# A change to a kernel

A Trainium2 kernel in raw Bass. Each change is traced through the code before it is run; then its result is given, and at the end why.

## The inputs

From the reference program:

~~~python
kernel_name = 'mk_seq_postln_d1_jaxref_r4_32d902'
_drawn_inputs = setup_inputs
def setup_inputs(seed: int=0):
    np.random.seed(seed)
    _w = jnp.asarray
    def _L0_attn_setup():
        import jax, jax.numpy as jnp
        import numpy as np
        B, N, D_IN, D_OUT, HEADS = (4, 1024, 256, 256, 16)
        D_HEAD = D_OUT // HEADS
        key = jax.random.key(seed)
        ks = jax.random.split(key, 5)
        x = jax.random.normal(ks[0], (B, N, D_IN), dtype=jnp.float32)
        s_in = 1.0 / np.sqrt(D_IN)
        s_out = 1.0 / np.sqrt(D_OUT)
        Wq = jax.random.normal(ks[1], (D_IN, D_OUT), dtype=jnp.float32) * s_in
        Wk = jax.random.normal(ks[2], (D_IN, D_OUT), dtype=jnp.float32) * s_in
        Wv = jax.random.normal(ks[3], (D_IN, D_OUT), dtype=jnp.float32) * s_in
        Wo = jax.random.normal(ks[4], (D_OUT, D_OUT), dtype=jnp.float32) * s_out
        bo = jnp.zeros((D_OUT,), dtype=jnp.float32)
        return {'x': x, 'Wq': Wq, 'Wk': Wk, 'Wv': Wv, 'Wo': Wo, 'bo': bo}
    _L0_attn_in = _L0_attn_setup()
    def _L0_ffn_setup():
        import jax, jax.numpy as jnp
        import numpy as np
        TOP_K = 2
        CAP_FACTOR = 1.25
        def _gelu(x):
            return 0.5 * x * (1.0 + jnp.tanh(jnp.sqrt(2.0 / jnp.pi) * (x + 0.044715 * x ** 3)))
        key = jax.random.key(seed)
        ks = jax.random.split(key, 6)
        B, S, D, F, E = (4, 512, 256, 1024, 8)
        return {'hidden_states': jax.random.normal(ks[0], (B, S, D), dtype=jnp.float32), 'wr': jax.random.normal(ks[1], (E, D), dtype=jnp.float32) * 0.02, 'w1': jax.random.normal(ks[2], (E, D, F), dtype=jnp.float32) * 0.02, 'b1': jnp.zeros((E, F), dtype=jnp.float32), 'w2': jax.random.normal(ks[3], (E, F, D), dtype=jnp.float32) * 0.02, 'b2': jnp.zeros((E, D), dtype=jnp.float32)}
    _L0_ffn_in = _L0_ffn_setup()
    _d = {'L0_attn_x': _L0_attn_in['x'], 'L0_attn_Wq': _L0_attn_in['Wq'], 'L0_attn_Wk': _L0_attn_in['Wk'], 'L0_attn_Wv': _L0_attn_in['Wv'], 'L0_attn_Wo': _L0_attn_in['Wo'], 'L0_attn_bo': _L0_attn_in['bo'], 'L0_ffn_wr': _L0_ffn_in['wr'], 'L0_ffn_w1': _L0_ffn_in['w1'], 'L0_ffn_b1': _L0_ffn_in['b1'], 'L0_ffn_w2': _L0_ffn_in['w2'], 'L0_ffn_b2': _L0_ffn_in['b2']}
    _x0 = _d['L0_attn_x']
    _d['L0_attn_x'] = jax.random.normal(jax.random.fold_in(jax.random.key(seed), 1), (16, 1024, 256), dtype=_x0.dtype)
    del _x0
    return _d
def setup_inputs(seed=0):
    import zlib
    import numpy as np
    out = dict(_drawn_inputs(seed))
    spreads = {'L0_attn_bo': (0.0, 0.1), 'L0_ffn_b1': (0.0, 0.306), 'L0_ffn_b2': (0.0, 0.1)}
    factors = {'L0_attn_Wq': 8.0, 'L0_attn_Wk': 8.0, 'L0_attn_Wv': 8.0, 'L0_attn_Wo': 8.0}
    for name, (base, spread) in spreads.items():
        noise = np.random.default_rng([zlib.crc32(name.encode()), seed]).standard_normal(out[name].shape)
        drawn = base * np.exp(spread * noise) if base else spread * noise
        out[name] = jnp.asarray(drawn.astype(out[name].dtype))
    for name, factor in factors.items():
        out[name] = (out[name] * factor).astype(out[name].dtype)
    return out
~~~

## The kernel

This version passes the check below. Parts that the changes do not touch are left out, as marked.

~~~python
import numpy as np
import concourse.bass as bass
from concourse import mybir
from contextlib import ExitStack
def build(nc, x, x_t, wq, wk, wv_t, wo, wo_t, bo, bo_t, wr_t, w1, b1_t, w2, b2, out):
    F = mybir.dt.float32
    R = mybir.dt.float32r
    I = mybir.dt.int32
    ALU = mybir.AluOpType
    ACT = mybir.ActivationFunctionType
    X = mybir.AxisListType.X
    NB, N, D = x.shape
    E, _, FF = w1.shape
    P = 128
    T = NB * N
    TILES = N // P
    PAIRS = TILES // 2
    DK = D // P
    FT = FF // P
    CAP = max(8, int(T * 2 // E * 1.25))
    SLOTS = E * CAP
    TCOLS = SLOTS // P
    BLK = 256
    UNITS = 4
    BT = BLK // P
# ... lines 26 to 28 left out
    EPS = 1e-5
    DROPPED = float(2 ** 23)
    assert FT == 2 * UNITS and CAP % BLK == 0 and NB % 2 == 0 and E % 2 == 0 and TILES == 8 and DK == 2 and FT == 8
# ... lines 32 to 41 stand in the diff
    with outer:
        def sem(name):
            return outer.enter_context(nc.semaphore(name))
        def sems(name, n):
            return [sem(f"{name}{i}") for i in range(n)]
        apart = sem("apart")
        def wait_apart(eng, which, value):
            eng.wait_ge(which, value)
            eng.sem_inc(apart, 1)
        def keep(name, shape, dt=F):
            return outer.enter_context(nc.sbuf_tensor(name, shape, dt))
# ... lines 53 to 67 left out
        with ExitStack() as phase:
            def sb(name, shape, dt=F):
                return phase.enter_context(nc.sbuf_tensor(name, shape, dt))
            def ps(name, shape):
                return phase.enter_context(nc.psum_tensor(name, shape, F))
            DX = D + E
# ... lines 74 to 94 left out
            zk, zq = sb("zk", [P, 2, DK]), sb("zq", [P, 2, TILES])
            rzk, rzq = sb("rzk", [P, DK]), sb("rzq", [P, TILES])
# ... lines 97 to 102 stand in the diff
            second = sb("second", [P, TILES, E])
            eq = sb("eq", [P, TILES, E])
            score = sb("score", [P, TILES, E])
            pick = sb("pick", [P, 2, TILES, E])
# ... lines 107 to 113 left out
            late = sb("late", [P, TILES, E])
            slot_f, slot_i = sb("slot_f", [P, 2, TILES]), sb("slot_i", [P, 2, TILES], I)
            slot_p, slot_c = sb("slot_p", [P, 2, TILES], I), sb("slot_c", [P, 2, TILES], I)
            gap, gap_exp = sb("gap", [P, TILES]), sb("gap_exp", [P, TILES])
            gate_sum = sb("gate_sum", [P, TILES])
# ... lines 119 to 128 stand in the diff
            early_in = x1_sb[1][:, :, :].rearrange("p t d -> p (t d)")
            wv_in = late_in[:, 0:DK * D].rearrange("p (k d) -> p k d", k=DK)
# ... lines 131 to 148 left out
            pads_made, pads_stored = sem("pads_made"), sem("pads_stored")
# ... lines 150 to 156 left out
            g_hi_done, g_lo_done = sem("g_hi_done"), sem("g_lo_done")
            m_ready, m_raw_done, m_hi_done, m_lo_done = sem("m_ready"), sem("m_raw_done"), sem("m_hi_done"), sem("m_lo_done")
            o_ready, r_done, stats_done, mean_done = sem("o_ready"), sem("r_done"), sem("stats_done"), sem("mean_done")
            norm_step, norm_ready = sem("norm_step"), sem("norm_ready")
            x1_done, x1_stored = sem("x1_done"), sems("x1_stored", 2)
            mask_ready, rank_ready = sem("mask_ready"), sem("rank_ready")
# ... lines 163 to 168 stand in the diff
            def batches(eng, body, peeled=1):
                for pair in range(peeled):
                    for u in range(2):
                        body(pair, u, pair == 0 and u == 0, False)
                with eng.Fori(peeled, NB // 2 - 1) as pair:
                    for u in range(2):
                        body(pair, u, False, False)
                for u in range(2):
                    body(NB // 2 - 1, u, False, u == 1)
            block_a = phase.enter_context(nc.Block())
            @block_a.sync
            def _(sp):
# ... lines 181 to 199 left out
                sp.wait_ge(xt_lo_done, 2)
# ... lines 201 to 234 stand in the diff
                count = [0]
                def made(ins):
                    count[0] += 1
                    ins.then_inc(const_step, 1)
                    pool.wait_ge(const_step, count[0])
# ... lines 240 to 252 left out
                made(nc.gpsimd.tensor_copy(slot_base[:, :], ints[:, 1, :]))
                made(nc.gpsimd.tensor_copy(slot_next[:, :], slot_base[:, :]))
                made(nc.gpsimd.tensor_scalar(slot_end[:, :], slot_base[:, :], float(CAP), None, ALU.add))
# ... lines 256 to 262 stand in the diff
                    wait_apart(pool, mean_done, b + 1)
                    nc.gpsimd.tensor_scalar(rstd[:, :], mean_var[:, :, 1], EPS, None, ALU.add).then_inc(norm_step, 1)
                    pool.wait_ge(norm_step, 3 * b + 1)
                    nc.gpsimd.tensor_tensor(rstd[:, :], rstd[:, :], minus_half[:, :], ALU.pow).then_inc(norm_step, 1)
                    pool.wait_ge(norm_step, 3 * b + 2)
# ... lines 268 to 273 stand in the diff
                        for c in range(2):
                            pool.indirect_dma_start(
# ... lines 276 to 289 stand in the diff
            @block_a.scalar
            def _(act):
                def split_xt_hi(b, u, first=False):
# ... lines 293 to 300 left out
                def q_softmax(b, u, j, x_free=None):
# ... lines 302 to 307 left out
                    nc.scalar.activation(x_raw[u][:, 2 * j:2 * j + 2, D:DX], q_ps[:, :, D:DX], ACT.Copy).then_inc(lx_done, 1)
                def normalize(b, u, half):
                    if half == 0:
                        act.wait_ge(norm_ready, b + 1)
                    for t in range(half * TILES // 2, (half + 1) * TILES // 2):
                        ins = nc.scalar.activation(x1_sb[u][:, t, 0:D], x1_sb[u][:, t, 0:D], ACT.Identity,
# ... lines 314 to 319 stand in the diff
                split_xt_hi(0, 0, True)
# ... lines 321 to 332 left out
                def body(pair, u, first, last):
# ... lines 334 to 360 left out
                        split_xt_hi(b + 2, u)
# ... lines 362 to 367 stand in the diff
                    if not first:
                        act.wait_ge(m_ready, b)
                    nc.scalar.activation(g_hi[:, :, :], g_sum, ACT.Copy).then_inc(g_hi_done, 1)
# ... lines 371 to 385 left out
                    if not first:
# ... lines 387 to 396 stand in the diff
                V = nc.vector
# ... lines 398 to 438 left out
                for i in range(DK):
# ... lines 440 to 446 stand in the diff
                        ins.then_inc(route_step, 1)
                        state["k"] += 1
                        dve.wait_ge(route_step, ROUTE_STEPS * b + state["k"])
# ... lines 450 to 474 left out
                    def address(pair, scattered):
                        both = slot[:, :, :].rearrange("p (a t) e -> p a t e", a=1).broadcast_to([P, 2, TILES, E])
                        step(V.tensor_tensor(pick[:, :, :, :], pick[:, :, :, :], both, ALU.mult))
                        step(V.tensor_reduce(slot_f[:, :, :], pick[:, :, :, :], X, ALU.add))
                        step(V.tensor_copy(slot_i[:, :, :], slot_f[:, :, :]))
# ... lines 480 to 491 stand in the diff
                        V.tensor_tensor(gate[:, 1, :], gap_exp[:, :], gate[:, 0, :], ALU.mult).then_inc(slots_ready, 1)
                        assert state["k"] == ROUTE_STEPS, state["k"]
                    return choose, scale_gap, ranked, place, address, gates
                def split_weights_lo(half):
                    part = slice(half * W1, (half + 1) * W1)
                    dve.wait_ge(w_hi_done, half + 1)
                    V.tensor_tensor(w_lo[0][:, part], w_raw[:, part], w_hi[0][:, part].bitcast(F), ALU.subtract).then_inc(w_split, 1)
# ... lines 499 to 504 stand in the diff
                    ins.then_inc(mean_done, 1)
                def body(pair, u, first, last):
# ... lines 507 to 550 left out
                    def qt(j):
                        dve.wait_ge(qt_hi_done, PAIRS * b + j + 1)
                        V.tensor_tensor(qt_lo[:, j % 2, :], t_ps[:, j % 2, :], qt_hi[:, j % 2, :].bitcast(F),
                                        ALU.subtract).then_inc(qt_lo_done, 1)
                    def residual(j):
# ... lines 556 to 562 stand in the diff
                                                   ALU.mult, ALU.add).then_inc(r_done, 1)
# ... lines 564 to 770 left out
        with ExitStack() as phase:
            def sb(name, shape, dt=F):
                return phase.enter_context(nc.sbuf_tensor(name, shape, dt))
            def ps(name, shape):
# ... lines 775 to 785 stand in the diff
            h_lo = sb("h_lo", [P, UNITS, 2 * BLK], R)
# ... lines 787 to 798 stand in the diff
            y_raw_done, y_done, b2_loaded = sem("y_raw_done"), sem("y_done"), sem("b2_loaded")
            block_b = phase.enter_context(nc.Block())
            def blocks_of(eng, e):
                return (eng.value_load(plan[0:1, bass.ds(e, 1)], min_val=4, max_val=BLOCKS),
# ... lines 803 to 815 stand in the diff
                sp.dma_start(table_in[:, :, :].rearrange("p c w -> p (c w)"), table_rows).then_inc(table_loaded, 16)
                sp.dma_start(b2_sb[:, :], b2.rearrange("(a e) d -> a (e d)", a=1).broadcast_to([P, E * D])).then_inc(b2_loaded, 16)
                with sp.Fori(0, E - 1) as e:
                    sp.wait_ge(w_split, 2 + 8 * 2 * e)
                    load_expert(sp, e + 1)
            @block_b.gpsimd
            def _(pool):
# ... lines 823 to 880 stand in the diff
                        for i in range(2):
                            half = h_ps[:, g, i * BLK:(i + 1) * BLK]
                            nc.scalar.activation(half, half, ACT.Gelu_apprx_tanh,
                                                 bias=b1_sb[:, bass.ds(e * FT + 2 * g + i, 1)]).then_inc(gelu_done, 1)
# ... lines 885 to 924 stand in the diff
                                    ALU.add).then_inc(y_raw_done, 1)
# ... lines 926 to 941 stand in the diff
                    pe.wait_ge(gathered, 16 * BT * (n + 1))
# ... lines 943 to 950 left out
                def body(n, e, eu):
# ... lines 952 to 985 left out
                    down(1)
# ... lines 987 to 1066 stand in the diff
    from concourse.bass_utils import run_bass_kernel_spmd
    x = np.ascontiguousarray(L0_attn_x)
    NB, N, D = x.shape
    P, TILES = 128, N // 128
    E, FF = L0_ffn_b1.shape
# ... lines 1072 to 1088 left out
~~~

## The check

Each version is built for the chip and then run in the instruction-level simulator with its race detector on. The run must end, and the outputs must be finite and agree with the reference within bounds. A version can fail by a data race, a semaphore race, a deadlock, NaN or inf, wrong values, a read of memory that it has not written, or a refusal by the build. The simulator fills memory that was never written with NaN and refuses most reads of bytes that still belong to an earlier tile. The race detector takes semaphore waits and drains, with what follows from them, as order. Queue order serves between TensorE's matmuls and transposes, except in the row-tile case below; on another engine it does not order a compute instruction's write after an earlier compute instruction's read, whatever the distance. It also counts as data races, when nothing orders them, two engines on one PSUM bank and 32-partition quadrant, reads included; two matmuls from different row tiles of one tiling mode into one bank and quadrant; and two Pool instructions in which different Q7 cores both read or both write the same 16 partitions, the cores being counted from each operand's start partition. A wait on an engine's compute instruction covers its earlier compute instructions. Most reads of SBUF or PSUM bytes last written under another tensor's name are refused, padding included.

## Change 1, to the kernel above

~~~diff
--- before.py
+++ after.py
@@ -32,10 +32,10 @@
     x_rows = x.rearrange("b (p t) d -> b p (t d)", t=TILES)
     xt_rows = x_t.rearrange("b (k p) n -> b p k n", p=P)
     x1_dram = nc.dram_tensor("x1_rows", (T + BLK, D), F, kind="Internal").ap()
-    acc_dram = nc.dram_tensor("sum_rows", (T + BLK, D), F, kind="Internal").ap()
-    table_dram = nc.dram_tensor("slot_table", (SLOTS, 2), I, kind="Internal").ap()
+    EW = 4
+    table_dram = nc.dram_tensor("slot_table", (SLOTS, EW), I, kind="Internal").ap()
     x1_store = x1_dram[0:T, :].rearrange("(b p t) d -> b p (t d)", p=P, t=TILES)
-    acc_store = acc_dram[0:T, :].rearrange("(b p t) d -> b p (t d)", p=P, t=TILES)
+    out_dram = out.rearrange("b n d -> (b n) d")
     out_store = out.rearrange("b (p t) d -> b p (t d)", t=TILES)
     table_rows = table_dram.rearrange("(p c) w -> p (c w)", p=P)
     outer = ExitStack()
@@ -97,6 +97,8 @@
             stats = sb("stats", [P, TILES, 6])
             mean_var = sb("mean_var", [P, TILES, 2])
             rstd, nshift = sb("rstd", [P, TILES]), sb("nshift", [P, TILES])
+            again = [sb(f"again{i}", [P, TILES]) for i in range(2)]
+            alone = sb("alone", [P, TILES, D])
             minus_half = sb("minus_half", [P, TILES])
             tri_f, ones_f = sb("tri_f", [P, P]), sb("ones_f", [P, P])
             ident_r, tri_r, ones_r = sb("ident_r", [P, P], R), sb("tri_r", [P, P], R), sb("ones_r", [P, P], R)
@@ -119,10 +121,11 @@
             order_w = sb("order_w", [P, E])
             ints = sb("ints", [P, 2, E], I)
             where = [sb(f"where{i}", [P, 2, TILES], I) for i in range(2)]
-            entry = [sb(f"entry{i}", [P, 2, TILES, 2], I) for i in range(2)]
+            entry = [sb(f"entry{i}", [P, 2, TILES, EW], I) for i in range(2)]
+            leads = sb("leads", [P, 2, TILES], I)
             blocks_f = sb("blocks_f", [P, 2 * E + 1])
             counts = sb("counts", [P, E])
-            pad_entries = sb("pad_entries", [P, TCOLS, 2], I)
+            pad_entries = sb("pad_entries", [P, TCOLS, EW], I)
             zero_rows = sb("zero_rows", [P, D])
             warm = sb("warm", [P, 1])
             late_in = x1_sb[0][:, :, :].rearrange("p t d -> p (t d)")
@@ -163,6 +166,8 @@
             gap_ready, gap_exp_done = sem("gap_ready"), sem("gap_exp_done")
             route_step, slots_ready = sem("route_step"), sem("slots_ready")
             entries_written = sems("entries_written", 2)
+            again_step = sem("again_step")
+            again_done, alone_done, alone_stored = sem("again_done"), sem("alone_done"), sem("alone_stored")
             const_step = sem("const_step")
             w_hi_done = sem("w_hi_done")
             plan_step = sem("plan_step")
@@ -201,34 +206,41 @@
                 load_xt(2)
                 sp.wait_ge(pads_made, 2)
                 sp.dma_start(table_rows, pad_entries[:, :, :].rearrange("p c w -> p (c w)")).then_inc(pads_stored, 16)
-                for rows_dram in (x1_dram, acc_dram):
-                    for t in range(BT):
-                        sp.dma_start(rows_dram[T + t * P:T + (t + 1) * P, :], zero_rows[:, :]).then_inc(pads_stored, 16)
+                for t in range(BT):
+                    sp.dma_start(x1_dram[T + t * P:T + (t + 1) * P, :], zero_rows[:, :]).then_inc(pads_stored, 16)
                 load_expert(sp, 0)
                 sp.dma_start(b1_sb[:, :], b1_t).then_inc(bias_loaded, 16)
                 sp.wait_ge(xt_lo_done, 3)
                 load_xt(3)
+                def store_alone(b):
+                    sp.wait_ge(alone_done, b + 1)
+                    sp.dma_start(out_store[b], alone[:, :, :].rearrange("p t d -> p (t d)")).then_inc(alone_stored, 16)
                 def body(pair, u, x_left=True, xt_left=True):
                     b = pair * 2 + u
                     if x_left:
                         sp.wait_ge(r_done, (b + 1) * TILES)
                         load_x(b + 2, u)
+                    if not (isinstance(pair, int) and pair == 0 and u == 0):
+                        store_alone(b - 1)
                     if xt_left:
                         sp.wait_ge(xt_lo_done, b + 4)
                         load_xt(b + 4)
                     sp.wait_ge(x1_done, b + 1)
-                    for rows in (x1_store, acc_store):
-                        sp.dma_start(rows[b].rearrange("p (t d) -> p t d", d=D), x1_sb[u][:, :, 0:D]).then_inc(x1_stored[u], 16)
-                with sp.Fori(0, NB // 2 - 2) as pair:
+                    sp.dma_start(x1_store[b].rearrange("p (t d) -> p t d", d=D), x1_sb[u][:, :, 0:D]).then_inc(x1_stored[u], 16)
+                for u in range(2):
+                    body(0, u)
+                with sp.Fori(1, NB // 2 - 2) as pair:
                     for u in range(2):
                         body(pair, u)
                 for u in range(2):
                     body(NB // 2 - 2, u, xt_left=False)
                 for u in range(2):
                     body(NB // 2 - 1, u, x_left=False, xt_left=False)
+                store_alone(NB - 1)
                 for u in range(2):
-                    sp.wait_ge(x1_stored[u], 32 * (NB // 2))
-                sp.wait_ge(pads_stored, 16 * (1 + 2 * BT))
+                    sp.wait_ge(x1_stored[u], 16 * (NB // 2))
+                sp.wait_ge(alone_stored, 16 * NB)
+                sp.wait_ge(pads_stored, 16 * (1 + BT))
                 sp.wait_ge(bias_loaded, 16)
             @block_a.gpsimd
             def _(pool):
@@ -256,7 +268,9 @@
                 nc.gpsimd.memset(minus_half[:, :], -0.5).then_inc(consts_made, 1)
                 nc.gpsimd.memset(zero_rows[:, :], 0.0).then_inc(pads_made, 1)
                 made(nc.gpsimd.memset(pad_entries[:, :, :], 0))
-                nc.gpsimd.iota(pad_entries[:, :, 0].rearrange("p (a t) -> p a t", t=BT), pattern=[[0, TCOLS // BT], [P, BT]], base=T, channel_multiplier=1).then_inc(pads_made, 1)
+                for w in range(2):
+                    made(nc.gpsimd.iota(pad_entries[:, :, w].rearrange("p (a t) -> p a t", t=BT), pattern=[[0, TCOLS // BT], [P, BT]], base=T, channel_multiplier=1))
+                nc.gpsimd.memset(leads[:, :, :], 0).then_inc(pads_made, 1)
                 def norm_chain(b):
                     if not (isinstance(b, int) and b == 0):
                         pool.wait_ge(x1_done, b)
@@ -268,6 +282,16 @@
                     nc.gpsimd.tensor_tensor(nshift[:, :], mean_var[:, :, 0], rstd[:, :], ALU.mult).then_inc(norm_step, 1)
                     wait_apart(pool, norm_step, 3 * b + 3)
                     nc.gpsimd.tensor_scalar(nshift[:, :], nshift[:, :], -1.0, None, ALU.mult).then_inc(norm_ready, 1)
+                def norm_again(b, u):
+                    if not (isinstance(b, int) and b < 2):
+                        pool.wait_ge(alone_done, b - 1)
+                    nc.gpsimd.tensor_tensor(again[u][:, :], mean_var[:, :, 1], rstd[:, :], ALU.mult).then_inc(again_step, 1)
+                    pool.wait_ge(again_step, 3 * b + 1)
+                    nc.gpsimd.tensor_tensor(again[u][:, :], again[u][:, :], rstd[:, :], ALU.mult).then_inc(again_step, 1)
+                    wait_apart(pool, again_step, 3 * b + 2)
+                    nc.gpsimd.tensor_scalar(again[u][:, :], again[u][:, :], EPS, None, ALU.add).then_inc(again_step, 1)
+                    pool.wait_ge(again_step, 3 * b + 3)
+                    nc.gpsimd.tensor_tensor(again[u][:, :], again[u][:, :], minus_half[:, :], ALU.pow).then_inc(again_done, 1)
                 def scatter(b, u):
                     wait_apart(pool, slots_ready, b + 1)
                     for t in range(TILES):
@@ -276,14 +300,16 @@
                                 out=table_dram, out_offset=bass.IndirectOffsetOnAxis(ap=where[u][:, c, t:t + 1], axis=0),
                                 in_=entry[u][:, c, t, :], in_offset=None,
                                 bounds_check=SLOTS - 1, oob_is_err=False).then_inc(entries_written[u], 16)
-                pool.wait_ge(pads_stored, 16 * (1 + 2 * BT))
+                pool.wait_ge(pads_stored, 16 * (1 + BT))
                 def body(pair, u, first, last):
                     b = pair * 2 + u
                     if not first:
                         norm_chain(b - 1)
+                        norm_again(b - 1, 1 - u)
                         scatter(b - 1, 1 - u)
-                batches(pool, body)
+                batches(pool, body, peeled=2)
                 norm_chain(NB - 1)
+                norm_again(NB - 1, 1)
                 scatter(NB - 1, 1)
                 for u in range(2):
                     pool.wait_ge(entries_written[u], 16 * 2 * TILES * (NB // 2))
@@ -314,6 +340,13 @@
                                                    bias=nshift[:, t:t + 1], scale=rstd[:, t:t + 1])
                     if half:
                         ins.then_inc(x1_done, 1)
+                def renormalize(b, u):
+                    act.wait_ge(again_done, b + 1)
+                    if not (isinstance(b, int) and b == 0):
+                        act.wait_ge(alone_stored, 16 * b)
+                    for t in range(TILES):
+                        ins = nc.scalar.activation(alone[:, t, :], x1_sb[u][:, t, 0:D], ACT.Copy, scale=again[u][:, t:t + 1])
+                    ins.then_inc(alone_done, 1)
                 def gate_exp(b):
                     act.wait_ge(gap_ready, b + 1)
                     nc.scalar.activation(gap_exp[:, :], gap[:, :], ACT.Exp).then_inc(gap_exp_done, 1)
@@ -362,6 +395,8 @@
                     kt_out(3)
                     if more:
                         q_softmax(b + 1, 1 - u, 1)
+                    if not first and not (isinstance(b, int) and b == 1):
+                        renormalize(b - 2, u)
                     if not first:
                         gate_exp(b - 1)
                     act.wait_ge(kt_used, PAIRS * (b + 1))
@@ -387,10 +422,13 @@
                         normalize(b - 1, 1 - u, 1)
                     if more:
                         k_softmax(b + 1, 1 - u, 1)
-                batches(act, body)
+                batches(act, body, peeled=2)
                 gate_exp(NB - 1)
                 for half in range(2):
                     normalize(NB - 1, 1, half)
+                renormalize(NB - 2, 0)
+                act.wait_ge(x1_done, NB)
+                renormalize(NB - 1, 1)
                 nc.scalar.activation(warm[:, :], rstd[:, 0:1], ACT.Gelu_apprx_tanh)
             @block_a.vector
             def _(dve):
@@ -440,7 +478,7 @@
                     V.tensor_tensor(wvo_lo[:, i, :], m_ps[i], wvo_hi[:, i, :].bitcast(F), ALU.subtract).then_inc(wvo_split, 1)
                 over_tiles = lambda a: a.rearrange("p (a e) -> p a e", a=1).broadcast_to([P, TILES, E])
                 over_experts = lambda a: a.rearrange("p (t a) -> p t a", a=1).broadcast_to([P, TILES, E])
-                ROUTE_STEPS = 23
+                ROUTE_STEPS = 25
                 def router(b, u, state):
                     logit = x1_sb[u][:, :, D:DX]
                     def step(ins):
@@ -480,12 +518,21 @@
                         V.tensor_scalar(slot_p[:, :, :], slot_i[:, :, :], P - 1, None, ALU.bitwise_and)
                         step(V.tensor_scalar(slot_c[:, :, :], slot_i[:, :, :], P.bit_length() - 1, None,
                                              ALU.arith_shift_right))
+                        V.tensor_tensor(leads[:, 0, :], slot_i[:, 1, :], slot_i[:, 0, :], ALU.is_ge)
+                        step(V.tensor_tensor(leads[:, 1, :], slot_i[:, 0, :], slot_i[:, 1, :], ALU.is_ge))
                         if scattered:
                             dve.wait_ge(entries_written[u], 16 * 2 * TILES * pair)
-                            V.tensor_scalar(entry[u][:, :, :, 0], entry[u][:, :, :, 0], 2 * N, None, ALU.add)
+                            step(V.tensor_scalar(entry[u][:, :, :, 0], entry[u][:, :, :, 0], 2 * N, None, ALU.add))
+                        else:
+                            state["k"] += 1
+                            V.tensor_copy(late[:, 0, :], slot_f[:, 0, :]).then_inc(route_step, 1)
+                        V.scalar_tensor_tensor(entry[u][:, :, :, 1], leads[:, :, :], DROPPED, entry[u][:, :, :, 0], ALU.mult, ALU.add)
+                        for c in range(2):
+                            V.scalar_tensor_tensor(entry[u][:, c, :, 3].bitcast(F), slot_f[:, 1 - c, :], DROPPED, leads[:, c, :],
+                                                   ALU.is_ge, ALU.is_ge)
                         V.scalar_tensor_tensor(where[u][:, :, :], slot_p[:, :, :], float(TCOLS), slot_c[:, :, :], ALU.mult, ALU.add)
                     def gates():
-                        gate = entry[u][:, :, :, 1].bitcast(F)
+                        gate = entry[u][:, :, :, 2].bitcast(F)
                         dve.wait_ge(gap_exp_done, b + 1)
                         step(V.tensor_scalar(gate_sum[:, :], gap_exp[:, :], 1.0, None, ALU.add))
                         step(V.reciprocal(gate[:, 0, :], gate_sum[:, :]))
@@ -499,6 +546,8 @@
                 def statistics(b, u):
                     for t in range(TILES):
                         V.bn_stats(stats[:, t, :], x1_sb[u][:, t, 0:D]).then_inc(stats_done, 1)
+                    if not (isinstance(b, int) and b == 0):
+                        dve.wait_ge(again_done, b)
                     wait_apart(dve, stats_done, TILES * (b + 1))
                     for t in range(TILES):
                         ins = V.bn_aggr(mean_var[:, t, :], stats[:, t, :])
@@ -556,7 +605,8 @@
                         if j == 0:
                             dve.wait_ge(lx_done, PAIRS * (b + 1))
                             if not (isinstance(pair, int) and pair == 0):
-                                dve.wait_ge(x1_stored[u], 32 * pair)
+                                dve.wait_ge(x1_stored[u], 16 * pair)
+                                dve.wait_ge(alone_done, b - 1)
                         for t in (2 * j, 2 * j + 1):
                             dve.wait_ge(o_ready, TILES * b + t + 1)
                             V.scalar_tensor_tensor(x1_sb[u][:, t, :], y_at[t % 2], rzq[:, t:t + 1], x_raw[u][:, t, :],
@@ -775,11 +825,14 @@
                 return phase.enter_context(nc.psum_tensor(name, shape, F))
             w_hi[1] = sb("w_hi1", [P, 2 * DK * FF], R)
             w_lo[1] = sb("w_lo1", [P, 2 * DK * FF], R)
-            table_in = sb("table_in", [P, TCOLS, 2], I)
-            table = sb("table", [P, BT + TCOLS + BT, 2], I)
-            pick_idx = sb("pick_idx", [P, BT], I)
-            put_idx = sb("put_idx", [P, BT], I)
-            put_gate = sb("put_gate", [P, BT])
+            table_in = sb("table_in", [P, TCOLS, EW], I)
+            table = sb("table", [P, BT + TCOLS + BT, EW], I)
+            pick_idx, base_idx, put_idx = (sb(f"{n}_idx", [P, BT], I) for n in ("pick", "base", "put"))
+            put_gate, put_last, put_part = (sb(f"put_{n}", [P, BT]) for n in ("gate", "last", "part"))
+            stats = sb("stats_b", [P, BT, 6])
+            mean_var = sb("mean_var_b", [P, BT, 2])
+            rstd, mean, minus_half = sb("rstd_b", [P, BT]), sb("mean_b", [P, BT]), sb("minus_half_b", [P, BT])
+            sb("spare", [P, 16])
             rows = sb("rows", [P, BT, D])
             xt_hi, xt_lo = sb("bt_hi", [P, DK, BLK], R), sb("bt_lo", [P, DK, BLK], R)
             h_hi = sb("h_hi", [P, UNITS, 2 * BLK], R)
@@ -787,12 +840,17 @@
             b2_sb = sb("b2_sb", [P, E * D])
             y_raw = sb("y_raw", [P, BT, D])
             y = sb("y", [P, BT, D])
+            x1_next = sb("x1_next", [P, BT, D])
+            base = sb("base", [P, BT, D])
             h_ps = ps("h_ps", [P, UNITS, 2 * BLK])
             y_ps = ps("y_ps", [P, BT, D])
             t_ps = ps("tb_ps", [P, 2 * BLK])
             table_loaded, table_padded = sem("table_loaded"), sem("table_padded")
             idx_ready, gathered = sem("idx_ready"), sem("gathered")
-            put_ready, added = sem("put_ready"), sem("added")
+            put_ready, put_done = sem("put_ready"), sem("put_done")
+            next_done, base_done, base_loaded = sem("next_done"), sem("base_done"), sem("base_loaded")
+            var_done, root_done = sem("var_done"), sem("root_done")
+            sum_step, base_ready, last_ready, put_idx_ready = sem("sum_step"), sem("base_ready"), sem("last_ready"), sem("put_idx_ready")
             xt_ready, bt_hi_done, bt_lo_done = sem("xt_ready"), sem("bt_hi_done"), sem("bt_lo_done")
             h_ready, gelu_done, h_hi_done, h_lo_done, h_used = (
                 sem("h_ready"), sem("gelu_done"), sem("h_hi_done"), sem("h_lo_done"), sem("h_used"))
@@ -803,13 +861,15 @@
                         eng.value_load(plan[0:1, bass.ds(e + E, 1)], min_val=0, max_val=(E - 1) * BLOCKS))
             def all_blocks(eng):
                 return eng.value_load(plan[0:1, 2 * E:2 * E + 1], min_val=4 * E, max_val=E * BLOCKS)
-            def experts(eng, body, between=None):
+            def experts(eng, body, between=None, first_body=None):
                 with eng.Fori(0, E // 2) as half:
                     for eu in range(2):
                         if between is not None:
                             between(half, eu)
                         blocks, before = blocks_of(eng, half * 2 + eu)
-                        with eng.Fori(0, blocks) as block:
+                        if first_body is not None:
+                            first_body(before, half * 2 + eu, eu)
+                        with eng.Fori(0 if first_body is None else 1, blocks) as block:
                             body(before + block, half * 2 + eu, eu)
             @block_b.sync
             def _(sp):
@@ -823,58 +883,99 @@
                 G = nc.gpsimd
                 G.memset(table[:, 0:BT, :], 0).then_inc(table_padded, 1)
                 G.memset(table[:, BT + TCOLS:, :], 0).then_inc(table_padded, 1)
-                pool.wait_ge(table_padded, 2)
-                G.iota(table[:, 0:BT, 0], pattern=[[P, BT]], base=T, channel_multiplier=1).then_inc(table_padded, 1)
-                G.iota(table[:, BT + TCOLS:, 0].rearrange("p (a t) -> p a t", t=BT), pattern=[[0, 1], [P, BT]], base=T, channel_multiplier=1).then_inc(table_padded, 1)
-                pool.wait_ge(table_padded, 4)
+                G.memset(minus_half[:, :], -0.5).then_inc(table_padded, 1)
+                pool.wait_ge(table_padded, 3)
+                for w in range(2):
+                    G.iota(table[:, 0:BT, w], pattern=[[P, BT]], base=T, channel_multiplier=1).then_inc(table_padded, 1)
+                    G.iota(table[:, BT + TCOLS:, w].rearrange("p (a t) -> p a t", t=BT), pattern=[[0, 1], [P, BT]], base=T, channel_multiplier=1).then_inc(table_padded, 1)
+                pool.wait_ge(table_padded, 7)
                 pool.wait_ge(table_loaded, 16)
                 EC = CAP // P
                 G.tensor_copy(table[:, BT:BT + EC, :], table_in[:, 0:EC, :]).then_inc(table_padded, 1)
-                pool.wait_ge(table_padded, 5)
+                pool.wait_ge(table_padded, 8)
+                def column(n, w):
+                    return table[:, bass.ds(n * BT, BT), w]
                 def gather(n):
-                    G.tensor_copy(pick_idx[:, :], table[:, bass.ds(n * BT + BT, BT), 0]).then_inc(idx_ready, 1)
+                    G.tensor_copy(pick_idx[:, :], column(n + 1, 0)).then_inc(idx_ready, 1)
                     wait_apart(pool, idx_ready, n + 1)
                     for t in range(BT):
                         pool.indirect_dma_start(
                             out=rows[:, t, :], out_offset=None, in_=x1_dram,
                             in_offset=bass.IndirectOffsetOnAxis(ap=pick_idx[:, t:t + 1], axis=0)).then_inc(gathered, 16)
-                def put(n):
-                    pool.wait_ge(added, 16 * BT * n + 16)
-                    G.tensor_copy(put_idx[:, :], table[:, bass.ds(n * BT, BT), 0])
-                    G.tensor_copy(put_gate[:, :], table[:, bass.ds(n * BT, BT), 1].bitcast(F)).then_inc(put_ready, 1)
-                    pool.wait_ge(y_done, n + 1)
-                    wait_apart(pool, put_ready, n + 1)
+                def root(n):
+                    pool.wait_ge(var_done, n + 1)
+                    G.tensor_tensor(rstd[:, :], rstd[:, :], minus_half[:, :], ALU.pow).then_inc(root_done, 1)
+                def take_up_sums(n):
+                    pool.wait_ge(base_done, n + 1)
+                    G.tensor_copy(base_idx[:, :], column(n + 1, 1)).then_inc(base_ready, 1)
+                    wait_apart(pool, base_ready, n + 1)
                     for t in range(BT):
                         pool.indirect_dma_start(
-                            out=acc_dram, out_offset=bass.IndirectOffsetOnAxis(ap=put_idx[:, t:t + 1], axis=0),
-                            in_=y[:, t, :], in_offset=None, compute_op=ALU.add).then_inc(added, 16)
+                            out=base[:, t, :], out_offset=None, in_=out_dram,
+                            in_offset=bass.IndirectOffsetOnAxis(ap=base_idx[:, t:t + 1], axis=0),
+                            bounds_check=T - 1, oob_is_err=False).then_inc(base_loaded, 16)
+                def scalars(n):
+                    G.tensor_copy(put_gate[:, :], column(n, 2).bitcast(F))
+                    G.tensor_copy(put_last[:, :], column(n, 3).bitcast(F)).then_inc(last_ready, 1)
+                    wait_apart(pool, last_ready, n + 1)
+                    G.tensor_scalar(put_part[:, :], put_last[:, :], -1.0, 1.0, ALU.mult, ALU.add).then_inc(put_ready, 1)
+                def put(n, more=True):
+                    pool.wait_ge(put_done, 16 * BT * n + 16)
+                    G.tensor_copy(put_idx[:, :], column(n, 0)).then_inc(put_idx_ready, 1)
+                    pool.wait_ge(y_done, n + 1)
+                    if more:
+                        scalars(n + 1)
+                    wait_apart(pool, put_idx_ready, n + 1)
+                    for t in range(BT):
+                        pool.indirect_dma_start(
+                            out=out_dram, out_offset=bass.IndirectOffsetOnAxis(ap=put_idx[:, t:t + 1], axis=0),
+                            in_=y[:, t, :], in_offset=None,
+                            bounds_check=T - 1, oob_is_err=False).then_inc(put_done, 16)
                 G.tensor_copy(put_idx[:, :], table[:, 0:BT, 0]).then_inc(table_padded, 1)
                 pool.wait_ge(y_raw_done, 1)
-                wait_apart(pool, table_padded, 6)
+                wait_apart(pool, table_padded, 9)
                 pool.indirect_dma_start(
-                    out=acc_dram, out_offset=bass.IndirectOffsetOnAxis(ap=put_idx[:, 0:1], axis=0),
-                    in_=y_raw[:, 0, :], in_offset=None, compute_op=ALU.add).then_inc(added, 16)
+                    out=out_dram, out_offset=bass.IndirectOffsetOnAxis(ap=put_idx[:, 0:1], axis=0),
+                    in_=y_raw[:, 0, :], in_offset=None,
+                    bounds_check=T - 1, oob_is_err=False).then_inc(put_done, 16)
                 gather(0)
+                scalars(0)
                 for e in range(1, E):
                     before = pool.value_load(plan[0:1, E + e:E + e + 1], min_val=4 * e, max_val=e * BLOCKS)
                     G.tensor_copy(table[:, bass.ds(before * BT + BT, EC), :],
                                   table_in[:, e * EC:(e + 1) * EC, :]).then_inc(table_padded, 1)
-                    pool.wait_ge(table_padded, 6 + e)
+                    pool.wait_ge(table_padded, 9 + e)
+                def first_body(n, e, eu):
+                    pool.wait_ge(next_done, n + 1)
+                    gather(n + 1)
+                    root(n)
+                    put(n)
+                    pool.wait_ge(put_done, 16 * BT * (n + 1) + 16)
+                    take_up_sums(n)
                 def body(n, e, eu):
-                    pool.wait_ge(xt_ready, n + 1)
+                    pool.wait_ge(next_done, n + 1)
                     gather(n + 1)
+                    take_up_sums(n)
+                    root(n)
                     put(n)
-                experts(pool, body)
+                experts(pool, body, first_body=first_body)
                 total = all_blocks(pool)
-                put(total)
-                pool.wait_ge(added, 16 * BT * (total + 1) + 16)
+                root(total)
+                put(total, False)
+                pool.wait_ge(put_done, 16 * BT * (total + 1) + 16)
                 pool.wait_ge(gathered, 16 * BT * (total + 1))
             @block_b.scalar
             def _(act):
                 def split_hi(n):
                     act.wait_ge(xt_ready, n + 1)
                     nc.scalar.activation(xt_hi[:, :, :].rearrange("p k n -> p (k n)"), t_ps[:, :], ACT.Copy).then_inc(bt_hi_done, 1)
+                def keep_rows(n):
+                    if not (isinstance(n, int) and n == 0):
+                        act.wait_ge(base_done, n)
+                    act.wait_ge(gathered, 16 * BT * (n + 1))
+                    nc.scalar.activation(x1_next[:, :, :], rows[:, :, :], ACT.Copy).then_inc(next_done, 1)
                 split_hi(0)
+                keep_rows(0)
                 def body(n, e, eu):
                     for g in range(UNITS):
                         wait_apart(act, h_ready, n * UNITS + g + 1)
@@ -885,40 +986,84 @@
                         act.wait_ge(gelu_done, n * FT + 2 * g + 2)
                         nc.scalar.activation(h_hi[:, g, :], h_ps[:, g, :], ACT.Copy).then_inc(h_hi_done, 1)
                     split_hi(n + 1)
+                    keep_rows(n + 1)
                 experts(act, body)
             @block_b.vector
             def _(dve):
                 V = nc.vector
+                V.memset(base[:, :, :], 0.0)
                 V.memset(y_raw[:, :, :], 0.0).then_inc(y_raw_done, 1)
                 def split_lo(n):
                     dve.wait_ge(bt_hi_done, n + 1)
                     V.tensor_tensor(xt_lo[:, :, :].rearrange("p k n -> p (k n)"), t_ps[:, :],
                                     xt_hi[:, :, :].rearrange("p k n -> p (k n)").bitcast(F), ALU.subtract).then_inc(bt_lo_done, 1)
-                def scale_y(n):
+                STEPS = 6
+                def add_up(n):
                     dve.wait_ge(y_raw_done, n + 1)
                     dve.wait_ge(put_ready, n + 1)
+                    if not (isinstance(n, int) and n == 0):
+                        dve.wait_ge(base_loaded, 16 * BT * n)
                     for t in range(BT):
-                        ins = V.tensor_scalar(y[:, t, :], y_raw[:, t, :], put_gate[:, t:t + 1], None, ALU.mult)
+                        ins = V.scalar_tensor_tensor(y_raw[:, t, :], y_raw[:, t, :], put_gate[:, t:t + 1], base[:, t, :],
+                                                     ALU.mult, ALU.add)
+                    ins.then_inc(sum_step, 1)
+                def next_base(n):
+                    dve.wait_ge(sum_step, STEPS * n + 1)
+                    dve.wait_ge(next_done, n + 1)
+                    V.tensor_copy(base[:, :, :], x1_next[:, :, :]).then_inc(base_done, 1)
+                def spread(n):
+                    dve.wait_ge(sum_step, STEPS * n + 1)
+                    for t in range(BT):
+                        ins = V.bn_stats(stats[:, t, :], y_raw[:, t, :])
+                    ins.then_inc(sum_step, 1)
+                    wait_apart(dve, sum_step, STEPS * n + 2)
+                    for t in range(BT):
+                        ins = V.bn_aggr(mean_var[:, t, :], stats[:, t, :])
+                    ins.then_inc(sum_step, 1)
+                    dve.wait_ge(sum_step, STEPS * n + 3)
+                    V.tensor_scalar(rstd[:, :], mean_var[:, :, 1], EPS, None, ALU.add).then_inc(var_done, 1)
+                    V.tensor_tensor(mean[:, :], mean_var[:, :, 0], put_last[:, :], ALU.mult).then_inc(sum_step, 1)
+                def factors(n):
+                    dve.wait_ge(root_done, n + 1)
+                    V.tensor_tensor(rstd[:, :], rstd[:, :], put_last[:, :], ALU.mult).then_inc(sum_step, 1)
+                    dve.wait_ge(sum_step, STEPS * n + 5)
+                    V.tensor_tensor(rstd[:, :], rstd[:, :], put_part[:, :], ALU.add).then_inc(sum_step, 1)
+                def finish_rows(n):
+                    dve.wait_ge(sum_step, STEPS * n + 6)
+                    dve.wait_ge(put_done, 16 * BT * n + 16)
+                    for t in range(BT):
+                        ins = V.tensor_scalar(y[:, t, :], y_raw[:, t, :], mean[:, t:t + 1], rstd[:, t:t + 1], ALU.subtract, ALU.mult)
                     ins.then_inc(y_done, 1)
                 split_lo(0)
                 dve.wait_ge(b2_loaded, 16)
                 CH = 2 * DK * FF // 8
-                def body(n, e, eu, turn=None):
+                def body(n, e, eu, turn=None, split=False):
+                    late = turn == 1
+                    if not late:
+                        add_up(n)
+                        next_base(n)
                     for g in range(UNITS):
                         dve.wait_ge(h_hi_done, n * UNITS + g + 1)
                         V.tensor_tensor(h_lo[:, g, :], h_ps[:, g, :], h_hi[:, g, :].bitcast(F), ALU.subtract).then_inc(h_lo_done, 1)
-                        if g == 1:
-                            scale_y(n)
+                        if late and g == 1:
+                            add_up(n)
+                            next_base(n)
+                        if g == (2 if late else 0):
+                            spread(n)
+                        if g == (3 if late else 1):
+                            factors(n)
+                            finish_rows(n)
                         if g == UNITS - 1:
                             split_lo(n + 1)
-                        if turn is not None:
-                            piece = turn * UNITS + g
+                        if split and turn != 1 and (g >= 1 if turn != 3 else g >= 2):
+                            piece = {0: 0, 2: 3, 3: 6}[turn] + g - (1 if turn != 3 else 2)
                             part = slice(piece * CH, (piece + 1) * CH)
                             dve.wait_ge(w_loaded, 32 * (e + 2))
                             V.tensor_copy(w_hi[1 - eu][:, part], w_raw[:, part]).then_inc(w_split, 1)
                             dve.wait_ge(w_split, 3 + e * 16 + piece * 2)
                             V.tensor_tensor(w_lo[1 - eu][:, part], w_raw[:, part], w_hi[1 - eu][:, part].bitcast(F),
                                             ALU.subtract).then_inc(w_split, 1)
+                    dve.wait_ge(y_done, n + 1)
                     wait_apart(dve, h_used, (n + 1) * UNITS)
                     V.tensor_tensor(y_raw[:, :, :], y_ps[:, :, :],
                                     b2_sb[:, bass.ds(e * D, D)].rearrange("p (a d) -> p a d", a=1).broadcast_to([P, BT, D]),
@@ -926,16 +1071,20 @@
                 def expert(half, eu, last):
                     e = half * 2 + eu
                     blocks, before = blocks_of(dve, e)
-                    for turn in range(2):
-                        body(before + turn, e, eu, None if last else turn)
-                    with dve.Fori(2, blocks) as block:
+                    for turn in range(4):
+                        body(before + turn, e, eu, turn, not last)
+                    with dve.Fori(4, blocks) as block:
                         body(before + block, e, eu)
                 with dve.Fori(0, E // 2 - 1) as half:
                     for eu in range(2):
                         expert(half, eu, False)
                 expert(E // 2 - 1, 0, False)
                 expert(E // 2 - 1, 1, True)
-                scale_y(all_blocks(dve))
+                total = all_blocks(dve)
+                add_up(total)
+                spread(total)
+                factors(total)
+                finish_rows(total)
             @block_b.tensor
             def _(pe):
                 def transpose_rows(n):
@@ -987,80 +1136,6 @@
                     down(2)
                     down(3)
                 experts(pe, body, between)
-        with ExitStack() as phase:
-            RING = 4
-            s_in = [phase.enter_context(nc.sbuf_tensor(f"s_in{i}", [P, TILES, D], F)) for i in range(RING)]
-            s_out = [phase.enter_context(nc.sbuf_tensor(f"s_out{i}", [P, TILES, D], F)) for i in range(RING)]
-            stats = phase.enter_context(nc.sbuf_tensor("stats_c", [P, RING, TILES, 6], F))
-            mean_var = phase.enter_context(nc.sbuf_tensor("mean_var_c", [P, RING, TILES, 2], F))
-            rstd = phase.enter_context(nc.sbuf_tensor("rstd_c", [P, RING, TILES], F))
-            nshift = phase.enter_context(nc.sbuf_tensor("nshift_c", [P, RING, TILES], F))
-            minus_half = phase.enter_context(nc.sbuf_tensor("minus_half_c", [P, TILES], F))
-            s_loaded, s_stored = sems("s_loaded", RING), sems("s_stored", RING)
-            half_made, stats_done, mean_done = sem("half_made"), sem("stats_done_c"), sem("mean_done_c")
-            norm_step, norm_ready, s_done = sem("norm_step_c"), sem("norm_ready_c"), sem("s_done")
-            block_c = phase.enter_context(nc.Block())
-            @block_c.sync
-            def _(sp):
-                def load(b, r):
-                    sp.dma_start(s_in[r][:, :, :].rearrange("p t d -> p (t d)"), acc_store[b]).then_inc(s_loaded[r], 16)
-                def store(b, r):
-                    sp.wait_ge(s_done, b + 1)
-                    sp.dma_start(out_store[b], s_out[r][:, :, :].rearrange("p t d -> p (t d)")).then_inc(s_stored[r], 16)
-                for r in range(RING):
-                    load(r, r)
-                with sp.Fori(0, NB // RING - 1) as turn:
-                    for r in range(RING):
-                        store(turn * RING + r, r)
-                        load(turn * RING + r + RING, r)
-                for r in range(RING):
-                    store(NB - RING + r, r)
-                for r in range(RING):
-                    sp.wait_ge(s_stored[r], 16 * (NB // RING))
-            @block_c.vector
-            def _(dve):
-                with dve.Fori(0, NB // RING) as turn:
-                    for r in range(RING):
-                        b = turn * RING + r
-                        dve.wait_ge(s_loaded[r], 16 * (turn + 1))
-                        for t in range(TILES):
-                            nc.vector.bn_stats(stats[:, r, t, :], s_in[r][:, t, :]).then_inc(stats_done, 1)
-                        wait_apart(dve, stats_done, TILES * (b + 1))
-                        for t in range(TILES):
-                            ins = nc.vector.bn_aggr(mean_var[:, r, t, :], stats[:, r, t, :])
-                        ins.then_inc(mean_done, 1)
-            @block_c.gpsimd
-            def _(pool):
-                G = nc.gpsimd
-                G.memset(minus_half[:, :], -0.5).then_inc(half_made, 1)
-                pool.wait_ge(half_made, 1)
-                with pool.Fori(0, NB // RING) as turn:
-                    for r in range(RING):
-                        b = turn * RING + r
-                        wait_apart(pool, mean_done, b + 1)
-                        G.tensor_scalar(rstd[:, r, :], mean_var[:, r, :, 1], EPS, None, ALU.add).then_inc(norm_step, 1)
-                        pool.wait_ge(norm_step, 3 * b + 1)
-                        G.tensor_tensor(rstd[:, r, :], rstd[:, r, :], minus_half[:, :], ALU.pow).then_inc(norm_step, 1)
-                        pool.wait_ge(norm_step, 3 * b + 2)
-                        G.tensor_tensor(nshift[:, r, :], mean_var[:, r, :, 0], rstd[:, r, :], ALU.mult).then_inc(norm_step, 1)
-                        wait_apart(pool, norm_step, 3 * b + 3)
-                        G.tensor_scalar(nshift[:, r, :], nshift[:, r, :], -1.0, None, ALU.mult).then_inc(norm_ready, 1)
-            @block_c.scalar
-            def _(act):
-                def body(turn, r):
-                    b = turn * RING + r
-                    act.wait_ge(norm_ready, b + 1)
-                    if not isinstance(turn, int):
-                        act.wait_ge(s_stored[r], 16 * turn)
-                    for t in range(TILES):
-                        ins = nc.scalar.activation(s_out[r][:, t, :], s_in[r][:, t, :], ACT.Identity,
-                                                   bias=nshift[:, r, t:t + 1], scale=rstd[:, r, t:t + 1])
-                    ins.then_inc(s_done, 1)
-                for r in range(RING):
-                    body(0, r)
-                with act.Fori(1, NB // RING) as turn:
-                    for r in range(RING):
-                        body(turn, r)
 def kernel(L0_attn_x, L0_attn_Wq, L0_attn_Wk, L0_attn_Wv, L0_attn_Wo, L0_attn_bo,
            L0_ffn_wr, L0_ffn_w1, L0_ffn_b1, L0_ffn_w2, L0_ffn_b2):
     import concourse.bacc as bacc
~~~

### Trace

1. The hunks in order.
- DRAM: `acc_dram` goes. `table_dram` rows grow to EW=4 words. `out_dram` is a row view of `out`.
- Block A buffers: `again`, `alone`, `leads`; `entry` and `pad_entries` are wider. New semaphores are `again_step`, `again_done`, `alone_done`, `alone_stored`.
- SP: `store_alone`, one x1 store per batch, smaller counts.
- Pool: pad iotas over two words, `leads` memset, `norm_again`, two peeled pairs.
- ACT: `renormalize`. DVE: ROUTE_STEPS 25, entry words 1 and 3, waits on `again_done` and `alone_done`.
- Block B buffers: wider tables, `x1_next`, `base`, `base_idx`, `put_last`, `put_part`, and statistics tiles.
- Block B Pool: `take_up_sums`, `root`, `scalars`, `put`, `first_body`, priming DMA into `out_dram`. ACT: `keep_rows`. DVE: in-place `add_up`, `spread`, `factors`, `finish_rows`, four peeled turns.
- Block C is removed.

2. Does the count of 25 hold? The old 23 gain one step for `leads` and one for the scattered add. The other arm does `state["k"] += 1` and one increment on a copy into `late[:, 0, :]`, [128, 8] from [128, 8]. The next `step` waits past it. Total 25.

3. Are the table flags right? With slot0 < slot1, `leads[0]` is 1 and `leads[1]` is 0. Word 1 of the leader is row + 2^23, above T-1, so its sum is not fetched. Word 3 is (other slot >= DROPPED) >= lead: 0 for a leader whose partner is kept, 1 for a leader whose partner is dropped, 1 for the follower. Values stay below 2^24, so fp32 arithmetic is exact. All four words are written before the `slots_ready` increment that frees the scatter.

4. `leads` is also memset by Pool, after `consts_made`. Is DVE's first write ordered after it? SP waits `pads_made` 2 before `load_xt(3)`, so work on batch 3's transposed input follows the memset. Where `address` of batch 0 sits relative to that is in lines left out, so this stays undecided.

5. Block A round trip, b=2. ACT runs `renormalize(0, 0)`: it waits `again_done` 1, from `norm_again(0)` in Pool body 1. `alone_done` becomes 1, and DVE's `residual` waits `alone_done` b-1 = 1 before overwriting `x1_sb[0]`. SP body 1 stores `alone`, and `renormalize(1)` waits `alone_stored` 16. `bn_aggr` for batch b waits `again_done` b, so `mean_var` is not overwritten under Pool's read. `again[u]` is rewritten only after `alone_done` b-1.

6. Can SP block ACT? SP body b waits `alone_done` b, which ACT body b+1 supplies. That body needs x of b+1 and xt of b+3, both loaded one SP body earlier. No cycle. At the tail, `renormalize(14)` follows `norm_ready` 16, `renormalize(15)` waits `x1_done` 16, and SP stores the last batch afterwards.

7. Block B setup counts: 3 memsets, 4 iotas make 7; the first table copy makes 8; the `put_idx` copy makes 9; each expert copy 9+e. These match the waits. `table_in` is 320·16 = 5120 bytes. The full SBUF total cannot be formed from the printed lines.

8. Rows: `gather(n+1)` used to wait `xt_ready`; now it waits `next_done` n+1. ACT posts that after `split_hi(n)` waited `xt_ready` n+1 and after the copy of `rows`, so both readers are covered. `x1_next` is overwritten only after `base_done`.

9. Partial sums: `put(n)` writes block n-1. At an expert's first block n0, `first_body` puts block n0-1 and waits `put_done` 32(n0+1)+16 before `take_up_sums(n0)`. In later bodies only same-expert rows can be in flight, and a token has two different experts. Pad indices are at least T and are skipped by `bounds_check=T - 1`.

10. DVE steps: add_up 1, bn_stats 2, bn_aggr 3, mean 4, rstd·last 5, +part 6, which is STEPS. `y_done` is awaited before `y_raw` is rewritten from `y_ps`. Weight pieces are 0-2 on turn 0, 3-5 on turn 2, 6-7 on turn 3: all eight. For n=0 the rows are zero, so variance plus EPS is positive and the power is finite. The last trip runs `add_up(total)`, with `base_loaded` 32·total supplied by `take_up_sums(total-1)`.

11. `y_raw` is new as a destination of `add_up`. Who still reads it at n=0? Pool primes with `in_=y_raw[:, 0, :]` and `.then_inc(put_done, 16)`. It then runs `gather(0)` and `scalars(0)`, whose last instruction raises `put_ready` to 1. Nothing between the priming DMA and that increment waits on `put_done`.

12. DVE's `add_up(0)` waits `y_raw_done` 1, already raised by the memset, and `put_ready` 1, then writes `y_raw[:, 0, :]`. Before it stand `split_lo(0)`, which leads back to `gathered` 32, and `b2_loaded`. Does `gathered` cover the priming DMA? It counts other DMAs, issued after it on the same queue. The Trainium skill's DMA page on two DMAs through one engine says queue placement does not order them and completion semaphores are the ordering available. So the read by the priming DMA and the write by `add_up(0)` have no wait on `put_done` between them.

13. How did the earlier text order this? There `put(0)` waited `added` 16 before raising `put_ready` 1, and the first rewrite of `y_raw` came after `scale_y(0)` waited for `put_ready`. Moving `scalars(0)` ahead of `put(0)` and making the sum in place removes that path. The first DVE `put_done` wait is in `finish_rows(0)`, after the write.

14. One mitigating fact: the priming indices start at T with bound T-1, so every row is skipped. If a skipped source row is not recorded as a read, no conflict appears. The printed lines do not settle that. The instruction nevertheless names `y_raw[:, 0, :]` as its source, and its completion is unawaited.

15. Weighing: counts, flags, partial-sum order and block A round trips close. The `leads` memset is undecided. The printed pair with no wait on `put_done` between its members is the priming DMA's source read against `add_up(0)` writing `y_raw`, on every schedule. Since no data moves there, values would stay right, and the forecast is a report from the race detector, with doubt over how skipped rows count.

Verdict before the run: it fails with a data race (chance of passing: 42 in 100).

### Result

The version passed the check.

## Why change 1 passed

A near version failed with a data race:

~~~text
RaceCondition: Single-core race (core 0)
WRITE(mean_var) without proper synchronization with prior op READ(mean_var) which is Pool instruction #31, but this WRITE is only synchronized with Pool instructions through #30.
Prior Instruction I-242 :  PL TensorTensor out=[dt.float32@again0_set:[[8, 128], [1, 8]]] in=[dt.float32@mean_var_set+1:[[16, 128], [2, 8]], dt.float32@rstd_set:[[8, 128], [1, 8]]] op=AluOpType.mult  update:S[again_step]++1
Current Instruction I-1750 : DVE BNStatsAggregate out=[dt.float32@mean_var_set:[[16, 128], [1, 2]]] in=[dt.float32@stats_set:[[48, 128], [1, 6]]] 
~~~

From that version to this one:

~~~diff
--- before.py
+++ after.py
@@ -547,4 +547,6 @@
                     for t in range(TILES):
                         V.bn_stats(stats[:, t, :], x1_sb[u][:, t, 0:D]).then_inc(stats_done, 1)
+                    if not (isinstance(b, int) and b == 0):
+                        dve.wait_ge(again_done, b)
                     wait_apart(dve, stats_done, TILES * (b + 1))
                     for t in range(TILES):
@@ -1062,4 +1064,5 @@
                             V.tensor_tensor(w_lo[1 - eu][:, part], w_raw[:, part], w_hi[1 - eu][:, part].bitcast(F),
                                             ALU.subtract).then_inc(w_split, 1)
+                    dve.wait_ge(y_done, n + 1)
                     wait_apart(dve, h_used, (n + 1) * UNITS)
                     V.tensor_tensor(y_raw[:, :, :], y_ps[:, :, :],
~~~

The place most easily broken is `mean_var`. The change adds a later Pool reader of it: `norm_again` computes `again[u]` from `mean_var[:, :, 1]` and `rstd`, after `norm_chain` has already raised `norm_ready`. DVE reuses the one `mean_var` tile for each batch in `bn_aggr`.

`dve.wait_ge(again_done, b)` keeps it right. `norm_again(b-1)` brings `again_done` to b with its `pow`, and Pool reaches that `pow` only after waits on `again_step` that begin with the `mean_var` read. For b=1, one increment is needed and batch 0 supplies it.

The near version lacked that wait. It also lacked `dve.wait_ge(y_done, n + 1)` in block B, which guards `y_raw` and has no part in the reported pair. Its message names exactly this pair: Pool TensorTensor I-242, reading `mean_var` and updating `again_step`, against DVE BNStatsAggregate I-1750. DVE was synchronized through Pool #30, and the read was #31. Before the change `norm_chain` made the last Pool read of `mean_var`, and DVE's existing order already reached past it; #30 is likely its closing `norm_ready` instruction.

The deciding rule, from the check and the message, is that a write needs a wait covering the earlier read on another engine. A wait that covers an earlier Pool instruction does not cover a later one.

On a chip. No chip run of this version is shown, and a pass in the simulator leaves that open.

The trace in hindsight. Step 15 went wrong. It ranked as present "on every schedule" a pair that step 14 had left open. The priming DMA names `in_=y_raw[:, 0, :]`, and steps 11 to 13 correctly find no wait on `put_done` before `add_up(0)` writes `y_raw`.

But the assumption was that only a wait on `put_done` could order that read. The printed `G.iota(table[:, 0:BT, w], ... base=T` puts every priming index at T or above, and `bounds_check=T - 1, oob_is_err=False` skips all 128 rows. That was step 14's reason to doubt the conflict. No run isolates this pair. In the passing version `add_up(0)` still has no wait on `put_done` before it writes `y_raw`.

Step 4's `leads` question stays undecided on the printed lines, though no race was reported. Step 5 named the `mean_var` wait that mattered, but the final weighing gave it no place as the riskiest access.

To carry over. When a helper adds a later read of a tile reused each batch, check that the next writer waits on an increment at or after that read, not only on the older reader's signal. When a suspected DMA conflict rests on the DRAM rows of an indirect transfer, work out which rows its indices and bound let through before ranking it as certain.
